# A change to a kernel

A Trainium2 kernel in raw Bass. Each change is traced through the code before it is run; then its result is given, and at the end why.

## The inputs

From the reference program:

~~~python
kernel_name = 'mk_vit_tower_cls_d2_tok_img768_r4_31c7b2'
~~~

The reference program's inputs, by name, type and shape:

~~~text
x: float32 [32, 3, 128, 128]
cls_tok: float32 [1, 1, 192]
L0_tok_a1_n1g: float32 [147]
L0_tok_a1_n1b: float32 [147]
L0_tok_a1_kqvw: float32 [147, 192]
L0_tok_a1_kqvb: float32 [192]
L0_tok_a1_projw: float32 [64, 64]
L0_tok_a1_projb: float32 [64]
L0_tok_a1_n2g: float32 [64]
L0_tok_a1_n2b: float32 [64]
L0_tok_a1_w1: float32 [64, 64]
L0_tok_a1_b1: float32 [64]
L0_tok_a1_w2: float32 [64, 64]
L0_tok_a1_b2: float32 [64]
L0_tok_a1_w: float32 [32, 64]
L0_tok_a2_n1g: float32 [576]
L0_tok_a2_n1b: float32 [576]
L0_tok_a2_kqvw: float32 [576, 192]
L0_tok_a2_kqvb: float32 [192]
L0_tok_a2_projw: float32 [64, 64]
L0_tok_a2_projb: float32 [64]
L0_tok_a2_n2g: float32 [64]
L0_tok_a2_n2b: float32 [64]
L0_tok_a2_w1: float32 [64, 64]
L0_tok_a2_b1: float32 [64]
L0_tok_a2_w2: float32 [64, 64]
L0_tok_a2_b2: float32 [64]
L0_tok_a2_w: float32 [32, 64]
L0_tok_proj_w: float32 [576, 192]
L0_tok_proj_b: float32 [192]
L0_attn_QW_w: float32 [192, 192]
L0_attn_QW_b: float32 [192]
L0_attn_KW_w: float32 [192, 192]
L0_attn_KW_b: float32 [192]
L0_attn_VW_w: float32 [192, 192]
L0_attn_VW_b: float32 [192]
L0_attn_OW_w: float32 [192, 192]
L0_attn_OW_b: float32 [192]
L0_ffn_ln1_g: float32 [192]
L0_ffn_ln1_b: float32 [192]
L0_ffn_qkv_w: float32 [576, 192]
L0_ffn_proj_w: float32 [192, 192]
L0_ffn_proj_b: float32 [192]
L0_ffn_ln2_g: float32 [192]
L0_ffn_ln2_b: float32 [192]
L0_ffn_gate_w: float32 [8, 192]
L0_ffn_gate_b: float32 [8]
L0_ffn_w1: float32 [8, 768, 192]
L0_ffn_b1: float32 [8, 768]
L0_ffn_w2: float32 [8, 192, 768]
L0_ffn_b2: float32 [8, 192]
L1_attn_A_w1: float32 [192, 384]
L1_attn_A_b1: float32 [384]
L1_attn_A_w2: float32 [384, 16]
L1_attn_A_b2: float32 [16]
L1_attn_B_w1: float32 [192, 384]
L1_attn_B_b1: float32 [384]
L1_attn_B_w2: float32 [384, 16]
L1_attn_B_b2: float32 [16]
L1_attn_C_w1: float32 [192, 384]
L1_attn_C_b1: float32 [384]
L1_attn_C_w2: float32 [384, 16]
L1_attn_C_b2: float32 [16]
L1_attn_d_w1: float32 [192, 192]
L1_attn_d_b1: float32 [192]
L1_attn_d_w2: float32 [192, 192]
L1_attn_d_b2: float32 [192]
L1_attn_D_param: float32 [192]
L1_attn_log_dt: float32 [192]
L1_ffn_Wg: float32 [8, 192]
L1_ffn_bg: float32 [8]
L1_ffn_W1: float32 [8, 469, 192]
L1_ffn_W2: float32 [8, 469, 192]
L1_ffn_W3: float32 [8, 192, 469]
~~~

## The kernel

This version passes the check below. Parts that the changes do not touch are left out, as marked.

~~~python
from contextlib import ExitStack
import concourse.bass as bass
from concourse import mybir
from concourse.alu_op_type import AluOpType as ALU
ACT = mybir.ActivationFunctionType
F32 = mybir.dt.float32
I32, U32 = mybir.dt.int32, mybir.dt.uint32
AX_X = mybir.AxisListType.X
PARTS = 128
BANK = 512
IMAGES, CHANNELS, SIDE = 32, 3, 128
EMB, FEATS = 64, 32
# ... lines 13 to 15 left out
def spread(ap, axis, n):
    shape = list(ap.shape)
    return ap.unsqueeze(axis).broadcast_to(shape[:axis] + [n] + shape[axis:])
def wait(eng, sem, n):
    if not isinstance(n, int) or n > 0:
        eng.wait_ge(sem, n)
class Stage:
    def __init__(self, nc, ctx, name):
        self.nc, self.ctx, self.name = nc, ctx, name
    def sbuf(self, name, shape, dtype=F32):
        return self.ctx.enter_context(self.nc.sbuf_tensor(f"{self.name}_{name}", shape, dtype))
    def psum(self):
        return self.ctx.enter_context(self.nc.psum_tensor(f"{self.name}_psum", [PARTS, 8 * BANK], F32))
    def sem(self, name):
        return self.nc.alloc_semaphore(name=f"{self.name}_{name}")
# ... lines 31 to 35 left out
class Later:
    KT = [(0, 128), (128, 128), (256, 128), (384, 128), (512, 65)]
    TAPS, DIM_IN = 9, 576
    def __init__(self, nc, ctx, src, w, pw, pb):
        self.nc, self.src, self.w, self.pw, self.pb = nc, src, w, pw, pb
        st = Stage(nc, ctx, "a2w")
        self.ident = st.sbuf("ident", [PARTS, PARTS])
# ... lines 43 to 50 left out
        self.X = [st.sbuf(f"X{p}", [PARTS, 4, self.DIM_IN]) for p in range(2)]
# ... lines 52 to 56 left out
        self.g2, self.n2b, self.b1r = (st.sbuf(n, [PARTS, 1]) for n in ("g2", "n2b", "b1r"))
# ... lines 58 to 72 left out
    def load(self, sp, step):
        w = self.w
        if step == 0:
            sp.wait_ge(self.s_clear, 7)
            for odd in range(2):
                p0, count = EMB * odd, self.TAPS // 2 + 1 - odd
# ... lines 79 to 84 left out
        elif step == 1:
            for half in range(2):
                p0 = EMB * half
# ... lines 88 to 93 left out
        else:
# ... lines 95 to 97 left out
            for odd in range(2):
                p0, count = EMB * odd, self.TAPS // 2 + 1 - odd
# ... lines 100 to 147 left out
def patches(nc, name, image, rows_c, dst, w, later):
    quads, tiles, steps = 2, 8, IMAGES
    KERN, MAIN, REM, SLOT = 147, 126, 21, 32
# ... lines 151 to 156 left out
    with ExitStack() as ctx:
        st = Stage(nc, ctx, name)
        ps = st.psum()
        ident = later.ident
        W = st.sbuf("W", [PARTS, COLS])
# ... lines 162 to 165 left out
        b1 = st.sbuf("b1", [PARTS, 1])
        b2 = st.sbuf("b2", [PARTS, EMB])
        mhalf = st.sbuf("mhalf", [PARTS, 8])
        epst = st.sbuf("eps", [PARTS, 8])
# ... lines 170 to 176 stand in the diff
            return each * (i - p + 2) // 2 if isinstance(i, int) else (i - p) * (each // 2) + each
        SPANS = ((2, 33), (0, 35), (0, 35), (0, 34))
        def copy(eng, i, p):
            eng.dma_start(dram(rows_c, i * IMG + 2 * LINE, [(SIDE, CHANNELS), (LINE, SIDE), (1, SIDE)]),
                          dram(image, i * (CHANNELS * SIDE * SIDE), [(SIDE * SIDE, CHANNELS), (SIDE, SIDE), (1, SIDE)])).then_inc(s["copied%d" % p], 16)
        def load(eng, i, p):
            wait(eng, s["norm"], i - 1)
            eng.sem_inc(s["load"], 1)
            eng.wait_ge(s["copied%d" % p], twice(16, i, p))
            eng.sem_inc(s["load"], 1)
            for ob, (x0, n) in enumerate(SPANS):
                eng.dma_start(X[p][32 * ob:32 * ob + 32, :, x0:x0 + n],
                              dram(rows_c, i * IMG + 32 * ob - 2 + x0, [(4 * LINE, 32), (SIDE, 21), (1, n)])).then_inc(s["x_in%d" % p], 16)
        with ExitStack() as ctx2:
            s2 = Stage(nc, ctx2, name + "_prep")
            s_w, s_v, s_id, s_ready, s_small, s_clear, s_mask, s_raw, s_gain, s_mean, s_wide, s_kq, s_kqs, s_feat, s_wb, s_b1, s_row, s_gb, s_pad = (
                s2.sem(n) for n in ("w", "v", "id", "ready", "small", "clear", "mask", "raw", "gain", "mean", "wide", "kq", "kqs", "feat", "wb", "b1", "row", "gb", "pad"))
            gb = s2.sbuf("gb", [2, KERN])
# ... lines 195 to 210 left out
            g2 = s2.sbuf("g2", [PARTS, 1])
# ... lines 212 to 216 left out
            def _(sp):
# ... lines 218 to 221 left out
                for ky in range(7):
                    for r in range(4 if ky == 6 else 1):
                        to = Wrem[SLOT * r + 1:SLOT * r + 1 + REM] if ky == 6 else W[REM * ky:REM * ky + REM]
# ... lines 225 to 229 left out
                for half_ in range(2):
                    p0 = EMB * half_
# ... lines 232 to 318 left out
            def _(pe):
# ... lines 320 to 333 left out
                nc.tensor.matmul(main, Call[0:SLOT, 0:MAIN], Wrem[0:SLOT, 0:3 * EMB], start=False, stop=True).then_inc(s_mean, 1)
                nc.tensor.matmul(rem, Crem[0:MAIN, :], W[0:MAIN, 0:3 * EMB], start=False, stop=False)
                nc.tensor.matmul(rem, Crem[0:SLOT, :], Wrem[0:SLOT, 0:3 * EMB], start=False, stop=True).then_inc(s_mean, 1)
# ... lines 337 to 341 left out
                for n, rows in enumerate((MAIN, PARTS)):
                    pe.wait_ge(s_kqs, n + 1)
                    nc.tensor.matmul(ps[0:rows, (5 + n) * BANK:(5 + n) * BANK + 2 * FEATS], WT[:, n, 0:rows], WB[:], start=True, stop=True).then_inc(s_feat, 1)
# ... lines 345 to 352 left out
        R = st.sbuf("R", [PARTS, tiles, SLOT])
# ... lines 354 to 358 left out
        sq = st.sbuf("sq", [PARTS, tiles, 2, EMB])
        xd = st.sbuf("xd", [PARTS, tiles, 2])
        v1 = [st.sbuf(f"v1{p}", [PARTS, tiles, EMB + 1]) for p in range(2)]
# ... lines 362 to 367 stand in the diff
        rden = st.sbuf("rden", [PARTS, 2, 4])
        y = st.sbuf("y", [PARTS, tiles, EMB])
        yb = st.sbuf("yb", [PARTS, tiles, EMB])
# ... lines 371 to 375 left out
        G = st.sbuf("G", [PARTS, tiles // 2, PARTS])
        O = [st.sbuf(f"O{p}", [PARTS, tiles, EMB]) for p in range(2)]
        BDz = later.BDz
# ... lines 379 to 386 stand in the diff
        def windows(p, r0, n):
            return bass.AP(X[p][:].tensor, 35 * r0, [list(X[p][:].ap[0]), [4, tiles], [35, n], [1, 7]])
        def live(i):
            return 0 <= i < steps if isinstance(i, int) else True
# ... lines 391 to 399 left out
        def upto(n):
            return min(n, steps) if isinstance(n, int) else n
        block = ctx.enter_context(nc.Block())
        @block.sync
        def _(sp):
# ... lines 405 to 410 left out
            def store(i, p):
                sp.wait_ge(s["fin"], i + 1)
                sp.sem_inc(s["load"], 1)
# ... lines 414 to 437 left out
        def _(pool):
# ... lines 439 to 449 left out
            nc.gpsimd.affine_select(out=mask[:], in_=mask[:], compare_op=ALU.is_ge, fill=0.0, base=SLOT - 1,
                                    pattern=[[SLOT, 4]], channel_multiplier=-1).then_inc(s["ones"], 1)
# ... lines 452 to 456 left out
            def body(t, p):
                l = t - 3
                if live(t):
# ... lines 460 to 463 left out
                    nc.gpsimd.tensor_tensor(R[:, :, 1:1 + REM].rearrange("p t (a b) -> p t a b", b=7), windows(p, 18, 3),
                                            spread(spread(rstd[:], 2, 3), 3, 7), ALU.mult).then_inc(s["tail"], 1)
                    wait(pool, s["tm0"], t)
                    wait(pool, s["tm1"], t)
                    nc.gpsimd.tensor_tensor(H[:].rearrange("p t (a b) -> p t a b", b=7), windows(p, 0, 18),
                                            spread(spread(rstd[:], 2, 18), 3, 7), ALU.mult).then_inc(s["norm"], 1)
                if live(l):
# ... lines 471 to 474 left out
                    nc.gpsimd.tensor_tensor(yb[:], y[:], spread(b2[:], 1, tiles), ALU.add).then_inc(s["yb"], 1)
                if isinstance(t, int) and t == 4:
                    later.clear(pool)
            schedule(pool, body, 3)
# ... lines 479 to 484 stand in the diff
                for j in range(tiles):
                    nc.vector.bn_stats(stats[:, j, :], window(p, j)).then_inc(s["stat"], 1)
            def aggregate(i):
                dve.wait_ge(s["stat"], tiles * (i + 1))
                wait(dve, s["eps1"], i)
                dve.sem_inc(s["gate"], 1)
                for j in range(tiles):
                    nc.vector.bn_aggr(mv[:, j, :], stats[:, j, :]).then_inc(s["aggr"], 1)
            def exponent(i, q):
                tl = slice(4 * q, 4 * q + 4)
                dve.wait_ge(s["sq%d" % q], i + 1)
                nc.vector.reduce_sum(xd[:, tl, :], sq[:, tl, :, :], axis=AX_X).then_inc(s["xd%d" % q], 1)
                dve.wait_ge(s["xd%d" % q], i + 1)
                wait(dve, s["exp"], i)
                dve.wait_ge(s["v%d" % q], i + 1)
                nc.vector.tensor_tensor(z[:, :, tl, :].rearrange("p a t f -> p t a f"), KQ[q][:, :, 3 * EMB:COLS].rearrange("p t (a f) -> p t a f", a=2),
                                        spread(xd[:, tl, :], 3, FEATS), ALU.subtract).then_inc(s["z%d" % q], 1)
            def keep_kp(i):
                dve.wait_ge(s["kp"], i + 1)
                wait(dve, s["num"], 2 * i)
                nc.vector.tensor_tensor(BD[:], spread(KP, 1, 4), spread(mask[:], 2, EMB + 1), ALU.mult).then_inc(s["kps"], 1)
            def attend(i, p):
                dve.wait_ge(s["num"], 2 * (i + 1))
                for b in range(2):
                    nc.vector.tensor_scalar(den[:, b, :], NUM[b][:, :, EMB], 1e-8 * FEATS, None, ALU.add).then_inc(s["den"], 1)
                dve.wait_ge(s["den"], 2 * (i + 1))
                nc.vector.reciprocal(rden[:], den[:]).then_inc(s["rden"], 1)
# ... lines 512 to 515 left out
                    nc.vector.tensor_tensor(y[:, 4 * b:4 * b + 4, :], NUM[b][:, :, 0:EMB], spread(rden[:, b, :], 2, EMB), ALU.mult).then_inc(s["ymul"], 1)
# ... lines 517 to 524 left out
                dve.sem_inc(s["gate"], 1)
# ... lines 526 to 559 left out
        def _(act):
# ... lines 561 to 566 left out
            def values(i, q, p):
# ... lines 568 to 570 left out
                if isinstance(i, int) and i == 0:
                    act.wait_ge(s["ones"], 3)
                nc.scalar.copy(v1[p][:, tl, 0:EMB], KQ[q][:, :, 2 * EMB:3 * EMB]).then_inc(s["v%d" % q], 1)
            def body(t, p):
                m, k, l, n = t - 1, t - 2, t - 3, t - 4
                if live(n):
                    act.wait_ge(s["m1"], n + 1)
                    wait(act, s["m2"], n)
                    nc.scalar.activation(G[:].rearrange("p t c -> p (t c)"), bank(0, half), ACT.Gelu, bias=b1[:, 0:1]).then_inc(s["gelu"], 1)
                if live(m):
                    values(m, 0, 1 - p)
# ... lines 582 to 595 stand in the diff
                    nc.scalar.copy(yT[:].rearrange("p t c -> p (t c)"), bank(7, half)).then_inc(s["yts"], 1)
                if live(t):
                    for q in range(quads):
                        act.wait_ge(s["tm%d" % q], t + 1)
                        wait(act, s["kq%d" % q], t)
                        nc.scalar.copy(hT[0:MAIN, q, :], ps[0:MAIN, q * BANK:(q + 1) * BANK]).then_inc(s["th%d" % q], 1)
                    act.wait_ge(s["tr"], t + 1)
                    nc.scalar.copy(RQ[:, 0:256], bank(3)[:, 0:256]).then_inc(s["rem"], 1)
                if live(m):
                    act.wait_ge(s["z0"], m + 1)
                    act.wait_ge(s["z1"], m + 1)
                    wait(act, s["kv"], m)
                    wait(act, s["qt"], m)
                    nc.scalar.activation(kpq[:].rearrange("p a t f -> p (a t f)"), z[:].rearrange("p a t f -> p (a t f)"), ACT.Exp).then_inc(s["exp"], 1)
            schedule(act, body, 4)
        @block.tensor
        def _(pe):
            def turn_tail(i):
                pe.wait_ge(s["tail"], i + 1)
                if isinstance(i, int) and i == 0:
                    pe.wait_ge(s["ones"], 4)
                wait(pe, s["z0"], i)
# ... lines 618 to 630 left out
            def add_tails(i, tiles_):
                for q, r in tiles_:
                    last = nc.tensor.matmul(KQ[q][:, r, :], RQ[SLOT * r:SLOT * r + SLOT, PARTS * q:PARTS * q + PARTS],
                                            Wrem[SLOT * r:SLOT * r + SLOT, :], start=True, stop=False)
# ... lines 635 to 639 left out
            def first_half(i):
                pe.wait_ge(s["rem"], i + 1)
                wait(pe, s["z0"], i)
                wait(pe, s["z1"], i)
# ... lines 644 to 650 left out
                add_mains(i, ((0, 1), (0, 3))).then_inc(s["kq0"], 1)
            def last_mains(i):
                add_mains(i, ((1, 2), (1, 0))).then_inc(s["kq1"], 1)
            def keys_values(i, p):
# ... lines 655 to 662 stand in the diff
                for q in range(quads):
                    last = nc.tensor.transpose(bank(7)[:, 256 + PARTS * q:256 + PARTS * q + PARTS],
                                               kpq[:, 1, 4 * q:4 * q + 4, :].rearrange("p t f -> p (t f)"), ident[:])
                last.then_inc(s["qt"], 1)
            def project_keys(i):
                pe.wait_ge(s["kvs"], i + 1)
                nc.tensor.matmul(KP, kvT[:].rearrange("p r f -> p (r f)"), projw1[:], start=True, stop=True).then_inc(s["kp"], 1)
            def numerators(i):
                pe.wait_ge(s["kps"], i + 1)
                pe.wait_ge(s["rq"], i + 1)
                wait(pe, s["yts"], i)
                for q in range(quads):
                    nc.tensor.matmul(NUM[q].rearrange("p t c -> p (t c)"), RQ[:, 256 + PARTS * q:256 + PARTS * q + PARTS], BD[:].rearrange("p r c -> p (r c)"),
                                     start=True, stop=True).then_inc(s["num"], 1)
            def turn_y(i):
                pe.wait_ge(s["norm2"], i + 1)
                pe.wait_ge(s["rq"], upto(i + 2))
# ... lines 680 to 683 left out
            def mlp1(i):
# ... lines 685 to 688 left out
                nc.tensor.matmul(bank(0, half), w1[:], yT[:].rearrange("p t c -> p (t c)"), start=True, stop=True).then_inc(s["m1"], 1)
# ... lines 690 to 697 left out
            def body(t, p):
# ... lines 699 to 716 left out
                    second_half(t - 1)
                if live(t):
                    turn_main(t, 0)
                if live(t - 2):
# ... lines 721 to 726 stand in the diff
                        pe.wait_ge(s["z1"], steps)
                    later.tensor(pe, ps, t - steps - 1)
            schedule(pe, body, 5)
DIM, SEQ, HALF = 192, 65, 96
TOKENS = IMAGES * SEQ
TILE, NTILE = 104, 20
def tokens(nc, later, dst, h0, cls):
    tiles, steps, width = 4, IMAGES // 2, 577
    dim, COLS = 576, 256
    KT = later.KT
# ... lines 737 to 740 left out
    with ExitStack() as ctx:
        st = Stage(nc, ctx, "a2")
        ps = st.psum()
        ident, W, PW, projw1, w1, w2, b1, b2 = later.ident, later.W, later.PW, later.projw1, later.w1, later.w2, later.b1, later.b2
        projb, mask, mhalf, epst, X = later.projb, later.mask, later.mhalf, later.epst, later.X
# ... lines 746 to 752 left out
        v1 = st.sbuf("v1", [PARTS, tiles, EMB + 1])
        z = st.sbuf("z", [PARTS, 2, tiles, FEATS])
        kpq = st.sbuf("kpq", [PARTS, 2, tiles, FEATS])
        kvT = st.sbuf("kvT", [EMB + 1, 4, FEATS])
        Q = st.sbuf("Q", [PARTS, PARTS])
        BD = st.sbuf("BD", [PARTS, 4, EMB + 1])
        den, rden = st.sbuf("den", [PARTS, tiles]), st.sbuf("rden", [PARTS, tiles])
        vp, y, yb = st.sbuf("vp", [PARTS, tiles, EMB]), st.sbuf("y", [PARTS, tiles, EMB]), st.sbuf("yb", [PARTS, tiles, EMB])
# ... lines 761 to 773 left out
        def bank(b, n=BANK):
            return ps[:, b * BANK:b * BANK + n]
        KQ = ps[:, 2 * BANK:4 * BANK].rearrange("p (t c) -> p t c", c=COLS)
        KV, KP = ps[0:EMB + 1, 6 * BANK:6 * BANK + 2 * FEATS], ps[:, 6 * BANK + 64:6 * BANK + 64 + EMB + 1]
        NUM = ps[:, 6 * BANK + 192:6 * BANK + 192 + 4 * (EMB + 1)].rearrange("p (t c) -> p t c", c=EMB + 1)
        PM = ps[:, BANK + PARTS:BANK + PARTS + DIM]
        def live(i):
            return 0 <= i < steps
# ... lines 782 to 852 left out
                nc.gpsimd.tensor_tensor(yb[:], y[:], spread(b2[:], 1, tiles), ALU.add).then_inc(s["yb"], 1)
# ... lines 854 to 874 left out
                dve.sem_inc(s["gate"], 1)
# ... lines 876 to 898 left out
                nc.vector.tensor_scalar(den[:], NUM[:, :, EMB], 1e-8 * FEATS, None, ALU.add).then_inc(s["den"], 1)
# ... lines 900 to 904 left out
                nc.vector.tensor_tensor(y[:], NUM[:, :, 0:EMB], spread(rden[:], 2, EMB), ALU.mult).then_inc(s["ymul"], 1)
# ... lines 906 to 917 left out
                dve.sem_inc(s["gate"], 1)
# ... lines 919 to 1030 left out
        def _(pe):
            def turn(i, k):
# ... lines 1033 to 1057 left out
                c0, rows = KT[k]
# ... lines 1059 to 1085 left out
                nc.tensor.transpose(bank(7)[:, 256:256 + PARTS], kpq[:, 1, :, :].rearrange("p t f -> p (t f)"), ident[:]).then_inc(s["qt"], 1)
# ... lines 1087 to 1092 left out
                nc.tensor.matmul(KP, kvT[:].rearrange("p r f -> p (r f)"), projw1[:], start=True, stop=True).then_inc(s["kp"], 1)
# ... lines 1094 to 1100 left out
                nc.tensor.matmul(NUM.rearrange("p t c -> p (t c)"), Q[:], BD[:].rearrange("p t c -> p (t c)"), start=True, stop=True).then_inc(s["num"], 1)
# ... lines 1102 to 1115 left out
                nc.tensor.matmul(bank(0, half), w1[:], yT[:].rearrange("p t c -> p (t c)"), start=True, stop=True).then_inc(s["m1"], 1)
# ... lines 1117 to 1194 left out
def attention(nc, name, src, raw, rows, known, stats, w, second):
    HG = 6
    with ExitStack() as ctx:
        st = Stage(nc, ctx, name)
        ident = st.sbuf("ident", [PARTS, PARTS])
# ... lines 1200 to 1207 left out
        with ExitStack() as ctx2:
            s2 = Stage(nc, ctx2, name + "_prep")
            ps = s2.psum()
            xT = s2.sbuf("xT", [HALF + 1, 2, TOKENS])
            xn = s2.sbuf("xn", [TILE, NTILE, DIM])
# ... lines 1213 to 1216 left out
            s_w, s_mask, s_own, s_t, s_ts, s_b, s_c, s_g, s_qk, s_e, s_v, s_vs = (
# ... lines 1218 to 1327 left out
        with ExitStack() as ctx2:
            s2 = Stage(nc, ctx2, name + "_images")
            ps = s2.psum()
            PAIRS, MAIN, SLOTS = IMAGES // 2, SEQ - 1, HEADS
# ... lines 1332 to 1503 left out
class NormedColumns:
    BANKS = 2
    PER = 4
    COPIES = 2 * (NTILE // PER)
    PIECES = [(0, 4), (4, 12), (12, 20)]
    def __init__(self, nc, st, ps, src, rows, xT, ident, xn, affine=None, raw=None, known=None, halves=True):
        self.nc, self.ps, self.src, self.rows, self.xT, self.ident, self.xn = nc, ps, src, rows, xT, ident, xn
        self.affine, self.raw, self.rounds = affine, raw, 2 if raw is not None else 1
        self.known, self.halves = known, halves
# ... lines 1513 to 1516 left out
        self.gb = st.sbuf("norm_gb", [HALF, 2, 2])
        self.loaded, self.gains, self.ident_done, self.consts, self.stat, self.moment, self.root, self.normed, self.in_psum, self.turned = (
            st.sem("norm_" + n) for n in ("loaded", "gains", "ident", "consts", "stat", "moment", "root", "normed", "in_psum", "turned"))
# ... lines 1520 to 1532 left out
        for to in (self.xT if self.halves else None, other):
# ... lines 1534 to 1541 left out
    def normalise(self, dve, meanwhile=None):
        nc, rows, tmp = self.nc, self.rows, self.tmp
        if self.src is not None:
            dve.wait_ge(self.loaded, 16)
        for r in range(self.rounds):
# ... lines 1547 to 1558 left out
            to = self.xn if r == self.rounds - 1 else rows
            for n, (a, b) in enumerate(self.PIECES):
                dve.wait_ge(self.root, len(self.PIECES) * r + n + 1)
                for i in range(a, b):
                    nc.vector.tensor_scalar(to[:, i, :], frm[:, i, :], tmp[:, 0, i:i + 1], self.rstd[:, i:i + 1], ALU.subtract, ALU.mult).then_inc(self.normed, 1)
    def turn(self, pe, then=None):
        for n in range(self.COPIES):
            g, kb = n // 2, n % 2
            wait(pe, self.turned, n - self.BANKS + 1)
            for j in range(self.PER):
                tile = self.PER * g + j
                pe.wait_ge(self.normed, NTILE * (self.rounds - 1) + tile + 1)
                c = (1 + n % self.BANKS) * BANK + TILE * j
                if self.halves:
                    last = self.nc.tensor.transpose(self.ps[0:HALF, c:c + TILE], self.xn[:, tile, HALF * kb:HALF * kb + HALF], self.ident[0:TILE, 0:TILE])
# ... lines 1574 to 1581 stand in the diff
        if then:
            then(self.COPIES // 2 - 1)
    def copy(self, act):
        if self.affine:
            act.wait_ge(self.gains, 64)
# ... lines 1587 to 1599 stand in the diff
    NL1 = 11
    SPAN = SEQ + 1
    COLS = IMAGES * SPAN
    HCOLS = COLS // 2
# ... lines 1604 to 1611 left out
    with ExitStack() as ctx:
        st = Stage(nc, ctx, name)
        ident = st.sbuf("ident", [PARTS, PARTS])
# ... lines 1615 to 1620 left out
        s_rep = st.sem("rep")
        with ExitStack() as ctx2:
            s2 = Stage(nc, ctx2, name + "_mlp")
            xT = s2.sbuf("xT", [HALF + 1, 2, TOKENS])
# ... lines 1625 to 1638 left out
            xn = s2.sbuf("xn", [TILE, NTILE, DIM])
            ps = s2.psum()
            norm = NormedColumns(nc, s2, ps, None, rows, xT, ident, xn, known=known)
            s_w, s_l1, s_act, s_l2, s_e2, s_sc, s_dt, s_c, s_edge, s_one, s_dtr, s_sel, s_exp, s_cl, s_ln, s_gain, s_skip = (
# ... lines 1643 to 1724 left out
            def l1(ft):
                return (PARTS * ft, PARTS) if ft < 9 else (9 * PARTS + HALF * (ft - 9), HALF)
            @block.tensor
            def _(pe):
# ... lines 1729 to 1746 left out
                for g in range(groups):
                    for ft in range(NL1):
                        c0, rows_ = l1(ft)
# ... lines 1750 to 1760 left out
            def _(act):
# ... lines 1762 to 1767 left out
                def evacuate2(g):
# ... lines 1769 to 1771 left out
                    for i, (_, slot, _) in enumerate(slots):
                        p = slice(32 * slot, 32 * slot + STATE)
                        got = ps[p, 4 * BANK:4 * BANK + GROUP].rearrange("p (i c) -> p i c", c=SEQ)
# ... lines 1775 to 1801 left out
        with ExitStack() as ctx2:
# ... lines 1803 to 1805 left out
            X = [s2.sbuf(f"X{p}", [PARTS, HCOLS]) for p in range(2)]
# ... lines 1807 to 1810 left out
            s_e, s_coef, s_x, s_scan, s_prod, s_acc, s_ev, s_lay, s_ld = (
# ... lines 1812 to 1893 left out
        with ExitStack() as ctx2:
            s2 = Stage(nc, ctx2, name + "_last")
            ps = s2.psum()
            s_t, s_res = s2.sem("t"), s2.sem("res")
# ... lines 1898 to 1917 left out
def experts(nc, name, rows, base, h_out, known, stats, xs, ys, w, gated):
# ... lines 1919 to 1927 left out
    XW = 2 * DIM if gated else DIM
    with ExitStack() as ctx:
        st = Stage(nc, ctx, name)
# ... lines 1931 to 1934 left out
        ident = st.sbuf("ident", [PARTS, PARTS])
# ... lines 1936 to 1939 left out
        with ExitStack() as ctx2:
            s2 = Stage(nc, ctx2, name + "_route")
            xT = s2.sbuf("xT", [TILE, 2, TOKENS])
            xn = s2.sbuf("xn", [TILE, NTILE, DIM])
# ... lines 1944 to 1975 left out
            flatT = xT[:].rearrange("p a c -> p (a c)")
# ... lines 1977 to 1981 left out
            s_g, s_keep, s_zero, s_gt, s_gts, s_lg, s_cst, s_v, s_oh, s_rank, s_slot, s_exp, s_inv, s_up = (
                s2.sem(n) for n in ("g", "keep", "zero", "gt", "gts", "lg", "cst", "v", "oh", "rank", "slot", "exp", "inv", "up"))
            parts1 = 2 if gated else 1
            raw1 = [s2.sbuf(f"raw1{p}", [PARTS, parts1, nft, DIM]) for p in range(2)]
            raw2 = [s2.sbuf(f"raw2{p}", [HALF, 2, hidden]) for p in range(2)]
            s_in = [s2.sem(f"in{p}") for p in range(2)]
            s_b, s_t, s_e, s_gate, s_free = s2.sem("b"), s2.sem("t"), s2.sem("e"), s2.sem("gate"), s2.sem("free")
            whole = hidden // PARTS
            left = hidden - whole * PARTS
            jobs = []
            for part in range(parts1):
                for kb in range(2):
                    for f0 in range(0, nft, 4):
                        jobs.append((1, part, kb, fts[f0:f0 + 4]))
            for f0, (c0, k) in enumerate(fts):
                jobs.append((2, f0, 0, [(c0, k)]))
# ... lines 1998 to 2013 left out
            def _(sp):
# ... lines 2015 to 2038 left out
                if not gated:
                    sp.wait_ge(s_b, 32)
# ... lines 2041 to 2058 left out
                norm.roots(pool)
            @block.tensor
            def _(pe):
                def body(e, p):
                    pe.wait_ge(s_in[p], 16 * ndma * (e - p + 2) // 2 if isinstance(e, int) else (e - p) * (8 * ndma) + 16 * ndma)
                    for n, (kind, a, kb, ts) in enumerate(jobs):
                        wait(pe, s_e, njobs * e + n - (nbanks - 1))
                        if gated and kind == 1 and kb:
# ... lines 2067 to 2079 stand in the diff
                                last = nc.tensor.transpose(ps[0:k, b + HALF * h:b + HALF * h + HALF], raw2[p][:, h, c0:c0 + k], ident[0:HALF, 0:HALF])
                        last.then_inc(s_t, 1)
                pe.wait_ge(norm.ident_done, 2)
                pe.wait_ge(s_g, 32)
# ... lines 2084 to 2086 left out
                last.then_inc(s_gt, 1)
                first_experts(body)
                pe.wait_ge(s_gts, 1)
                def logits(g):
                    pe.wait_ge(norm.turned, 2 * (g + 1))
                    for i in range(norm.PER * g, norm.PER * (g + 1)):
                        for kb in range(2):
                            last = nc.tensor.matmul(ps[0:TILE, 2 * EXPERTS + EXPERTS * i:2 * EXPERTS + EXPERTS * i + EXPERTS],
                                                    xT[0:HALF + kb, kb, TILE * i:TILE * i + TILE], GT[0:HALF + kb, kb, :], start=(kb == 0), stop=(kb == 1))
                    last.then_inc(s_lg, 1)
                norm.turn(pe, logits)
                def rank():
                    pe.wait_ge(s_oh, 1)
                    pe.wait_ge(s_up, 2)
                    pe.wait_ge(norm.turned, norm.COPIES)
# ... lines 2102 to 2112 left out
            def _(dve):
# ... lines 2114 to 2180 left out
                got = ps[:, 2 * BANK:2 * BANK + ntiles]
                if gated:
                    nc.vector.tensor_copy(source[:], got)
                    link(nc.vector.tensor_scalar(away[:], got, 0.0, float(ROWS), ALU.is_equal, ALU.mult))
                    link(nc.vector.tensor_tensor(away[:], away[:], got, ALU.add))
                    nc.vector.tensor_scalar(target[:], away[:], -1.0, None, ALU.add)
                else:
                    link(nc.vector.tensor_copy(target[:], got))
# ... lines 2189 to 2195 left out
            def _(act):
                def body(e, p):
                    for n, (kind, a, kb, ts) in enumerate(jobs):
                        act.wait_ge(s_t, njobs * e + n + 1)
                        b = (3 + n % nbanks) * BANK
                        if kind == 1:
                            c0 = a * hidden + ts[0][0]
# ... lines 2203 to 2209 stand in the diff
                            else:
                                to = W1[0:HALF, kb, bass.ds(e, 1), c0:c0 + k].rearrange("p a c -> p (a c)")
                                nc.scalar.copy(to, ps[0:HALF, b:b + k]).then_inc(s_e, 1)
                        else:
                            k = ts[0][1]
                            to = W2[0:k, a, bass.ds(e, 1), :].rearrange("p a c -> p (a c)")
                            nc.scalar.copy(to, ps[0:k, b:b + DIM]).then_inc(s_e, 1)
                norm.ones(act)
                first_experts(body)
                norm.copy(act)
# ... lines 2220 to 2225 left out
        with ExitStack() as ctx2:
            s2 = Stage(nc, ctx2, name + "_tiles")
            ps = s2.psum()
            RING = 4
            X = [s2.sbuf(f"X{p}", [PARTS, XW]) for p in range(RING)]
            XT = [s2.sbuf(f"XT{p}", [PARTS if gated else HALF + 1, 2, PARTS]) for p in range(2)]
            GT = [s2.sbuf(f"GT{p}", [PARTS, nft, PARTS]) for p in range(2)]
            mine = [s2.sbuf(f"mine{p}", [HALF + 1, 2, hidden] if direct else [PARTS, cut]) for p in range(RING)]
            G = None if direct else s2.sbuf("G", [PARTS, hidden])
            act_out = s2.sbuf("act_out", [PARTS, hidden]) if gated else G
            Y = [s2.sbuf(f"Y{p}", [PARTS, DIM]) for p in range(2)]
            gb = s2.sbuf("gb", [HALF, 2, 2])
# ... lines 2238 to 2245 stand in the diff
                return ps[0:HALF, PARTS * kb:PARTS * kb + PARTS]
            def across(f, n):
                return ps[:, BANK + PARTS * f:BANK + PARTS * (f + n)]
            def hid(c):
# ... lines 2250 to 2255 left out
            def live(i):
                return 0 <= i < ntiles if isinstance(i, int) else True
# ... lines 2258 to 2265 left out
            def landed(t, n):
                return 16 * (t // RING + 1) if isinstance(t, int) else (t - n) * (16 // RING) + 16
# ... lines 2268 to 2294 left out
            def _(pool):
                def gather(t):
                    if t < ntiles:
                        wait(pool, s_y if gated else s_xt, t - RING + 1)
                        nc.gpsimd.indirect_dma_start(out=X[t % RING][:], out_offset=None, in_=dram(xs, 0, [(XW, TOKENS + 1), (1, XW)]),
                                                     in_offset=bass.IndirectOffsetOnAxis(ap=source[:, t:t + 1], axis=0)).then_inc(s_in[t % RING], 16)
                def scatter(t):
                    pool.wait_ge(s_y, t + 1)
                    wait(pool, s_out[(t - 1) % 2], 16 * ((t + 1) // 2))
                    if gated:
                        nc.gpsimd.indirect_dma_start(out=h_out, out_offset=bass.IndirectOffsetOnAxis(ap=target[:, t:t + 1], axis=0),
                                                     in_=Y[t % 2][:], in_offset=None, bounds_check=TOKENS - 1, oob_is_err=False).then_inc(s_out[t % 2], 16)
                    else:
                        nc.gpsimd.indirect_dma_start(out=dram(ys, 0, [(DIM, ROWS + TOKENS + 1), (1, DIM)]),
                                                     out_offset=bass.IndirectOffsetOnAxis(ap=target[:, t:t + 1], axis=0),
# ... lines 2310 to 2317 left out
            @block.tensor
            def _(pe):
                def turn(t, n):
# ... lines 2321 to 2329 stand in the diff
                    last.then_inc(s_xt, 1)
                def second(k, p):
                    e = expert(pe, k)
                    if direct:
                        pe.wait_ge(s_g1, 2 * k + 2)
                    else:
                        pe.wait_ge(s_gts, 2 * k + 2)
                    wait(pe, s_y, k - 1)
                    for f, (c0, w_) in enumerate(fts):
                        last = nc.tensor.matmul(made(p), GT[p][0:w_, f, :], W2[0:w_, f, bass.ds(e, 1), :].rearrange("p a c -> p (a c)"),
                                                start=(f == 0), stop=(f == nft - 1))
                    last.then_inc(s_l2, 1)
                def body_direct(t, n):
# ... lines 2343 to 2346 left out
                    if live(m):
                        q = (n - 1) % RING
                        pe.wait_ge(s_mine[q], 2 * landed(m, q))
                        pe.wait_ge(s_xts, m + 1)
                        wait(pe, s_g1, 2 * (m - 1))
                        for f in range(nft):
# ... lines 2353 to 2355 left out
                            if f in (3, nft - 1):
                                last.then_inc(s_l1, 1)
                    if live(k):
                        second(k, p)
                def body_turned(t, n):
# ... lines 2361 to 2364 left out
                    if live(m):
                        pe.wait_ge(s_g, gper * t)
                        wait(pe, s_gts, 2 * m)
                        for f, (c0, k) in enumerate(fts):
                            last = nc.tensor.transpose(ps[0:k, BANK + PARTS * f:BANK + PARTS * f + PARTS], G[:, c0:c0 + k], ident[:])
                        last.then_inc(s_gt, 1)
                    if live(t):
                        e = expert(pe, t)
                        pe.wait_ge(s_xts, t + 1)
                        wait(pe, s_g1, t if gated else 2 * t)
                        if gated:
                            wait(pe, s_g2, t)
# ... lines 2377 to 2382 stand in the diff
                    if live(m):
                        second(m, 1 - p)
                schedule(pe, body_direct if direct else body_turned)
            @block.scalar
            def _(act):
                if not gated:
                    act.wait_ge(s_gb, 64)
                def body_direct(t, n):
                    p = n % 2
                    m = t - 1
                    if live(m):
                        wait(act, s_l2, m - 1)
                        for c, (f, w_) in enumerate(((0, 4), (4, nft - 4))):
                            act.wait_ge(s_l1, 2 * m + c + 1)
                            nc.scalar.activation(GT[1 - p][:, f:f + w_, :].rearrange("p f c -> p (f c)"), hidT(1 - p, f, w_), ACT.Gelu).then_inc(s_g1, 1)
# ... lines 2398 to 2403 stand in the diff
                        nc.scalar.copy(GT[1 - p][:, 4:, :].rearrange("p f c -> p (f c)"), across(4, nft - 4)).then_inc(s_gts, 1)
                    if live(t):
                        for c in range(1 if gated else 2):
                            act.wait_ge(s_l1, 2 * t + c + 1)
                            if c == 0:
                                wait(act, s_g2 if gated else s_gt, t)
                            nc.scalar.activation(act_out[:, cut * c:cut * c + cut], hid(c), ACT.Silu if gated else ACT.Gelu).then_inc(s_g1, 1)
                schedule(act, body_direct if direct else body_turned)
            @block.vector
            def _(dve):
                if not gated:
                    for p in range(2):
                        nc.vector.memset(XT[p][HALF:HALF + 1, :, :], 1.0)
                    dve.wait_ge(s_gb, 64)
                def columns(t, p):
# ... lines 2419 to 2425 stand in the diff
                    last.then_inc(s_xts, 1)
                def finish(k, n):
                    p = n % 2
                    if not gated:
                        e = expert(dve, k)
                    dve.wait_ge(s_l2, k + 1)
                    if not isinstance(k, int) or k >= 2:
                        dve.wait_ge(s_out[p], 16 * (k // 2) if isinstance(k, int) else (k - p) * 8)
                    if gated:
                        nc.vector.tensor_tensor(Y[p][:], made(p), X[n][:, DIM:2 * DIM], ALU.add).then_inc(s_y, 1)
                    else:
                        nc.vector.tensor_tensor(Y[p][:], made(p), B2[:, bass.ds(e, 1), :].rearrange("p a c -> p (a c)"), ALU.add).then_inc(s_y, 1)
                def body(t, n):
# ... lines 2439 to 2442 left out
                    if live(m) and not direct:
                        dve.wait_ge(s_gt, t)
                        wait(dve, s_l2, m - 1)
                        if gated:
                            nc.vector.tensor_copy(GT[1 - p][:, 0:3, :].rearrange("p f c -> p (f c)"), across(0, 3)).then_inc(s_gts, 1)
                            w_ = fts[3][1]
                            nc.vector.tensor_copy(GT[1 - p][0:w_, 3, :], ps[0:w_, BANK + 3 * PARTS:BANK + 4 * PARTS]).then_inc(s_gts, 1)
                        else:
                            nc.vector.tensor_copy(GT[1 - p][:, 0:4, :].rearrange("p f c -> p (f c)"), across(0, 4)).then_inc(s_gts, 1)
# ... lines 2452 to 2490 left out
        return nc.dram_tensor(name, shape, F32, kind="Internal").ap()
# ... lines 2492 to 2537 left out
~~~

## The check

Each version is built for the chip and then run in the instruction-level simulator with its race detector on. The run must end, and the outputs must be finite and agree with the reference within bounds. A version can fail by a data race, a semaphore race, a deadlock, NaN or inf, wrong values, a read of memory that it has not written, or a refusal by the build. The simulator fills memory that was never written with NaN and refuses most reads of bytes that still belong to an earlier tile.

## Change 1, to the kernel above

~~~diff
--- before.py
+++ after.py
@@ -170,7 +170,7 @@
         X = [st.sbuf(f"X{p}", [PARTS, 21, 35]) for p in range(2)]
         names = ("x_in0", "x_in1", "out0", "out1", "copied0", "copied1", "border", "edge", "zero", "ones", "load", "gate",
                  "stat", "aggr", "eps1", "rstd1", "tail", "norm", "tr", "tm0", "tm1", "rem", "th0", "th1", "tails", "kq0", "kq1",
-                 "sq0", "sq1", "v0", "v1", "xd0", "xd1", "z0", "z1", "exp", "kv", "kvs", "qt", "rq", "kp", "kps", "num", "den", "rden", "ymul", "y", "yb",
+                 "sq0", "sq1", "v0", "v1", "xd0", "xd1", "z0", "z1", "exp", "kv", "kvp", "ke", "kvs", "same", "qt", "rq", "kp", "kps", "num", "den", "rden", "ymul", "y", "yb",
                  "stat2", "aggr2", "eps2", "rstd2", "norm2", "yt", "yts", "m1", "gelu", "m2", "fin")
         s = {n: st.sem(n) for n in names}
         def twice(each, i, p):
@@ -362,6 +362,9 @@
         z = st.sbuf("z", [PARTS, 2, tiles, FEATS])
         kpq = st.sbuf("kpq", [PARTS, 2, tiles, FEATS])
         kvT = st.sbuf("kvT", [EMB + 1, 4, FEATS])
+        kvP = st.sbuf("kvP", [PARTS, EMB + 1])
+        one = st.sbuf("one", [PARTS, FEATS])
+        same = st.sbuf("same", [PARTS, 4, FEATS])
         BD = st.sbuf("BD", [PARTS, 4, EMB + 1])
         mask = st.sbuf("mask", [PARTS, 4])
         den = st.sbuf("den", [PARTS, 2, 4])
@@ -379,8 +382,8 @@
         def bank(b, n=BANK):
             return ps[:, b * BANK:b * BANK + n]
         KQ = [ps[:, (2 + 2 * q) * BANK:(4 + 2 * q) * BANK].rearrange("p (t c) -> p t c", c=COLS) for q in range(quads)]
-        KV, KP = ps[0:EMB + 1, 6 * BANK:6 * BANK + FEATS], ps[:, 6 * BANK + 64:6 * BANK + 64 + EMB + 1]
-        NUM = [ps[:, 6 * BANK + 192:6 * BANK + 192 + 4 * (EMB + 1)].rearrange("p (t c) -> p t c", c=EMB + 1),
+        KV, KE, KP = ps[:, 6 * BANK:6 * BANK + EMB + 1], ps[0:EMB + 1, 6 * BANK:6 * BANK + PARTS], ps[:, 6 * BANK + 128:6 * BANK + 128 + EMB + 1]
+        NUM = [ps[:, 6 * BANK + 200:6 * BANK + 200 + 4 * (EMB + 1)].rearrange("p (t c) -> p t c", c=EMB + 1),
                ps[:, 7 * BANK:7 * BANK + 4 * (EMB + 1)].rearrange("p (t c) -> p t c", c=EMB + 1)]
         def window(p, j):
             return X[p][:, :, 4 * j:4 * j + 7]
@@ -479,6 +482,9 @@
         @block.vector
         def _(dve):
             dve.wait_ge(s["ones"], 7)
+            nc.vector.reduce_sum(one[:], ident[:].rearrange("p (r f) -> p f r", f=FEATS), axis=AX_X).then_inc(s["same"], 1)
+            dve.wait_ge(s["same"], 1)
+            nc.vector.tensor_copy(same[:], spread(one[:], 1, 4)).then_inc(s["same"], 1)
             def statistics(i, p):
                 wait(dve, s["aggr"], tiles * i)
                 dve.wait_ge(s["x_in%d" % p], twice(16 * IN_DMAS, i, p))
@@ -582,14 +588,18 @@
                     squares(m, 0)
                 if live(k):
                     act.wait_ge(s["kv"], k + 1)
-                    wait(act, s["kp"], k)
-                    nc.scalar.copy(kvT[:], spread(KV, 1, 4)).then_inc(s["kvs"], 1)
+                    wait(act, s["ke"], k)
+                    nc.scalar.copy(kvP[:], KV).then_inc(s["kvp"], 1)
                     act.wait_ge(s["qt"], k + 1)
                     wait(act, s["num"], 2 * k)
                     nc.scalar.copy(RQ[:, 256:256 + PARTS * quads], bank(7)[:, 256:256 + PARTS * quads]).then_inc(s["rq"], 1)
                 if live(m):
                     squares(m, 1)
                     values(m, 1, 1 - p)
+                if live(k):
+                    act.wait_ge(s["ke"], k + 1)
+                    wait(act, s["kp"], k)
+                    nc.scalar.copy(kvT[:].rearrange("p r f -> p (r f)"), KE).then_inc(s["kvs"], 1)
                 if live(l):
                     act.wait_ge(s["yt"], l + 1)
                     wait(act, s["m1"], l)
@@ -655,8 +665,14 @@
                 pe.wait_ge(s["exp"], i + 1)
                 wait(pe, s["ymul"], 2 * i - 1)
                 for j in range(tiles):
-                    last = nc.tensor.matmul(KV, v1[p][:, j, :], kpq[:, 0, j, :], start=(j == 0), stop=(j == tiles - 1))
+                    r = j % 4
+                    last = nc.tensor.matmul(KV[SLOT * r:SLOT * r + SLOT, :], kpq[:, 0, j, :], v1[p][:, j, :], start=(j < 4), stop=(j >= 4))
                 last.then_inc(s["kv"], 1)
+            def sum_keys(i):
+                pe.wait_ge(s["kvp"], i + 1)
+                if isinstance(i, int) and i == 0:
+                    pe.wait_ge(s["same"], 2)
+                nc.tensor.matmul(KE, kvP[:], same[:].rearrange("p r f -> p (r f)"), start=True, stop=True).then_inc(s["ke"], 1)
             def turn_queries(i):
                 pe.wait_ge(s["exp"], i + 1)
                 wait(pe, s["ymul"], 2 * i)
@@ -721,6 +737,8 @@
                     turn_queries(t - 2)
                 if live(t - 1):
                     last_mains(t - 1)
+                if live(t - 2):
+                    sum_keys(t - 2)
                 if isinstance(t, int) and steps + 1 <= t < steps + 4:
                     if t == steps + 1:
                         pe.wait_ge(s["z0"], steps)
@@ -1574,8 +1592,7 @@
                 elif kb == 0:
                     last = self.nc.tensor.transpose(self.ps[:, c:c + TILE], self.xn[:, tile, 0:PARTS], self.ident[0:TILE, 0:TILE])
                 else:
-                    self.nc.tensor.transpose(self.ps[0:EMB, c:c + TILE], self.xn[:, tile, PARTS:DIM], self.ident[0:TILE, 0:TILE])
-                    last = self.nc.tensor.matmul(self.ps[EMB:PARTS, c:c + TILE], self.xn[:, tile, PARTS:DIM], self.ident[0:TILE, 0:TILE], start=True, stop=True)
+                    last = self.nc.tensor.transpose(self.ps[0:EMB, c:c + TILE], self.xn[:, tile, PARTS:DIM], self.ident[0:TILE, 0:TILE])
             last.then_inc(self.in_psum, 1)
             if then and kb == 1 and g >= 1:
                 then(g - 1)
@@ -1587,13 +1604,16 @@
         for n in range(self.COPIES):
             g, kb = n // 2, n % 2
             act.wait_ge(self.in_psum, n + 1)
-            rows = HALF if self.halves else PARTS
+            rows = HALF if self.halves else EMB if kb else PARTS
             out = self.xT[0:rows, kb, self.PER * TILE * g:self.PER * TILE * (g + 1)]
             got = self.ps[0:rows, (1 + n % self.BANKS) * BANK:(1 + n % self.BANKS) * BANK + self.PER * TILE]
             if self.affine:
                 self.nc.scalar.activation(out, got, ACT.Identity, scale=self.gb[:, 0, kb:kb + 1], bias=self.gb[:, 1, kb:kb + 1]).then_inc(self.turned, 1)
             else:
-                self.nc.scalar.copy(out, got).then_inc(self.turned, 1)
+                last = self.nc.scalar.copy(out, got)
+                if kb and not self.halves:
+                    last = self.nc.scalar.copy(self.xT[EMB:PARTS, kb, self.PER * TILE * g:self.PER * TILE * (g + 1)], got)
+                last.then_inc(self.turned, 1)
 def state_space(nc, name, rows, known, stats, gains, bandc, w):
     GROUP = 4 * SEQ
     groups = TOKENS // GROUP
@@ -2067,13 +2087,9 @@
                             pe.sem_inc(s_free, 1)
                         b = (3 + n % nbanks) * BANK
                         if kind == 1:
-                            p0, m0, m1 = (EMB * a * kb, PARTS * kb, DIM if kb else PARTS) if gated else (0, HALF * kb, HALF * kb + HALF)
+                            m0, m1 = (PARTS * kb, DIM if kb else PARTS) if gated else (HALF * kb, HALF * kb + HALF)
                             for f, (c0, k) in enumerate(ts):
-                                to, part = ps[p0:p0 + m1 - m0, b + PARTS * f:b + PARTS * f + k], raw1[p][0:k, a, c0 // PARTS, m0:m1]
-                                if p0:
-                                    last = nc.tensor.matmul(to, part, ident[0:k, 0:k], start=True, stop=True)
-                                else:
-                                    last = nc.tensor.transpose(to, part, ident[0:k, 0:k])
+                                last = nc.tensor.transpose(ps[0:m1 - m0, b + PARTS * f:b + PARTS * f + k], raw1[p][0:k, a, c0 // PARTS, m0:m1], ident[0:k, 0:k])
                         else:
                             c0, k = ts[0]
                             for h in range(2):
@@ -2203,7 +2219,7 @@
                             k = sum(x[1] for x in ts)
                             if gated and kb:
                                 to = W1r[EMB * a:EMB * a + EMB, bass.ds(e, 1), 0:k].rearrange("p a c -> p (a c)")
-                                nc.scalar.copy(to, ps[EMB * a:EMB * a + EMB, b:b + k]).then_inc(s_e, 1)
+                                nc.scalar.copy(to, ps[0:EMB, b:b + k]).then_inc(s_e, 1)
                             elif gated:
                                 to = W1[:, bass.ds(e, 1), c0:c0 + k].rearrange("p a c -> p (a c)")
                                 nc.scalar.copy(to, ps[:, b:b + k]).then_inc(s_e, 1)
@@ -2238,8 +2254,8 @@
             s_in = [s2.sem(f"in{p}") for p in range(RING)]
             s_mine = [s2.sem(f"mine{p}") for p in range(RING)]
             s_out = [s2.sem(f"out{p}") for p in range(2)]
-            s_gb, s_xt, s_xts, s_l1, s_g1, s_g2, s_gt, s_gts, s_l2, s_y = (
-                s2.sem(n) for n in ("gb", "xt", "xts", "l1", "g1", "g2", "gt", "gts", "l2", "y"))
+            s_gb, s_xt, s_xts, s_xu, s_l1, s_g1, s_g2, s_gt, s_gts, s_l2, s_y = (
+                s2.sem(n) for n in ("gb", "xt", "xts", "xu", "l1", "g1", "g2", "gt", "gts", "l2", "y"))
             s_g = s_g2 if gated else s_g1
             gper = 1 if gated else 2
             def turned(kb):
@@ -2321,9 +2337,9 @@
                     pe.wait_ge(s_in[n], landed(t, n))
                     wait(pe, s_xts, t)
                     if gated:
+                        wait(pe, s_xu, t)
                         nc.tensor.transpose(ps[:, 0:PARTS], X[n][:, 0:PARTS], ident[:])
-                        nc.tensor.transpose(ps[0:EMB, PARTS:2 * PARTS], X[n][:, PARTS:DIM], ident[:])
-                        last = nc.tensor.matmul(ps[EMB:PARTS, PARTS:2 * PARTS], X[n][:, PARTS:DIM], ident[:], start=True, stop=True)
+                        last = nc.tensor.transpose(ps[0:EMB, 7 * BANK:7 * BANK + PARTS], X[n][:, PARTS:DIM], ident[:])
                     else:
                         for kb in range(2):
                             last = nc.tensor.transpose(turned(kb), X[n][:, HALF * kb:HALF * kb + HALF], ident[:])
@@ -2377,6 +2393,7 @@
                         for c in range(2):
                             nc.tensor.matmul(hid(c), XT[p][:, 0, :], W1[:, bass.ds(e, 1), cut * c:cut * c + cut].rearrange("p a c -> p (a c)"), start=True, stop=False)
                         pe.wait_ge(s_mine[n], landed(t, n))
+                        pe.wait_ge(s_xu, t + 1)
                         for c in range(2):
                             p0 = EMB * c
                             nc.tensor.matmul(hid(c), XT[p][p0:p0 + EMB, 1, :], mine[n][p0:p0 + EMB, :], start=False, stop=True).then_inc(s_l1, 1)
@@ -2398,6 +2415,12 @@
                 def body_turned(t, n):
                     p = n % 2
                     m = t - 1
+                    if live(t) and gated:
+                        act.wait_ge(s_xt, t + 1)
+                        wait(act, s_l1, 2 * (t - 1))
+                        for p0 in (0, EMB):
+                            last = nc.scalar.copy(XT[p][p0:p0 + EMB, 1, :], ps[0:EMB, 7 * BANK:7 * BANK + PARTS])
+                        last.then_inc(s_xu, 1)
                     if live(m) and nft > 4:
                         act.wait_ge(s_gt, t)
                         wait(act, s_l2, m - 1)
@@ -2419,7 +2442,7 @@
                     dve.wait_ge(s_xt, t + 1)
                     wait(dve, s_l1, 2 * (t - 1))
                     if gated:
-                        last = nc.vector.tensor_copy(XT[p][:].rearrange("p k c -> p (k c)"), ps[:, 0:2 * PARTS])
+                        last = nc.vector.tensor_copy(XT[p][:, 0, :], ps[:, 0:PARTS])
                     else:
                         for kb in range(2):
                             last = nc.vector.tensor_scalar(XT[p][0:HALF, kb, :], turned(kb), gb[:, 0, kb:kb + 1], gb[:, 1, kb:kb + 1], ALU.mult, ALU.add)
~~~

### Trace

1. Hunks in order.
- `names`: semaphores `kvp`, `ke`, `same` added.
- SBUF `kvP` [128,65], `one` [128,32], `same` [128,4,32], in all 260+128+512 = 900 bytes per partition.
- Bank 6: `KV` on 128 partitions, columns 0:65; `KE` on 65 partitions, columns 0:128; `KP` at 128:193; `NUM[0]` at 200:460.
- DVE prologue builds `one` and `same`.
- ACT: `kvP` copy in the old place, `kvT` copy later.
- PE: `keys_values` into four quadrants; new `sum_keys` after `last_mains`.
- `NormedColumns`: one 64-row transpose, two copies.
- Experts route: 64-row transposes at partition 0; `W1r` copy from `ps[0:EMB]`.
- Experts tiles: semaphore `xu`; second half of the columns goes through bank 7 and ACT; DVE copies only half 0.

2. Does the new arithmetic give the same `kvT`? For j, `kpq[:, 0, j, :]` is [128,32] stationary and `v1[p][:, j, :]` is [128,65] moving, so the output is [32,65], the shape of `KV[SLOT*r:SLOT*r+SLOT, :]`. j=0 and j=4 meet at partitions 0-31, j=3 and j=7 at 96-127. `one[p,f]` sums `ident[p, 32r+f]` over r: 1 where p mod 32 = f. `KE[c,(r',f)]` = sum over r of `kvP[32r+f, c]`, the full sum over eight tiles, repeated four times. `kvT[:].rearrange("p r f -> p (r f)")` is [65,128], as `KE` is. Values agree.

3. Do the start flags destroy a partial sum? Order is j=0..7, with `start=(j < 4)`. The Trainium skill's PSUM page puts the zero region at the bank times the written quadrants, so j=1 clears quadrant 1 only. At j=4 quadrant 0 still has its bits at columns 0:65, so it adds. `KP` and `NUM[0]` are each single start/stop matmuls, so losing their bits costs nothing. An output at partition 96 with 32 columns is one of the four column tile positions.

4. `KE` lies over `KV`: is each overwrite ordered? Image 0: `kv` reaches 1, ACT copies `KV`, `kvp` becomes 1; `sum_keys(0)` waits `kvp` ≥ 1. Then `ke`=1, ACT copies `KE`, `kvs`=1, and `project_keys(0)` waits for that. Image 1: `keys_values` waits `ymul` ≥ 1, which is the y product of `NUM[0]` for image 0; it follows `num`, `kps`, `kp`, `kvs` of image 0. The `KE` read is therefore over. Image 31 waits `ymul` ≥ 61, with the same chain.

5. Bank 6 has several users; does another engine meet the new accesses? While ACT reads `KV` or `KE` of image i, DVE's reads of `NUM[0]` for i-1 ended by `ymul` 2i-1, and its `KP` read for i needs `kp` i+1, after `kvs`. The PE's next bank-6 write is `project_keys(i)`, behind `kvs`. `turn_queries` is in bank 7. `NUM[0]` ends at 460, below 512, and `KP` ends at 193, below 200. No pair is left free.

6. SBUF reuse. `kvP` for image k: `wait(act, s["ke"], k)` shows the k-1 matmul has read it. `kvT`: `wait(act, s["kp"], k)` moved with its copy. `same`: DVE waits 1 between its two writes, and PE waits 2 on image 0. `ident` served the preparation before this block, and DVE first waits `ones` ≥ 7. The later images follow the first on PE.

7. Can the order PE and ACT now use lock? In body t PE issues `turn_queries(t-2)`, `last_mains(t-1)`, `sum_keys(t-2)`. ACT issues `kvp(t-2)`, `rq(t-2)`, `squares(m, 1)`, `values(m, 1, ...)`, then waits `ke`. Everything ACT wants before `ke` is issued on PE before `sum_keys`, and from ACT `sum_keys` wants only `kvp`, which is earlier on ACT. What of `project_keys`? Its call is in lines 699 to 716, not printed. `numerators(i)` needs `rq(i)`, produced after the end-of-body `turn_queries(i)`, hence it belongs to the next trip; the printed lines do not fix where `project_keys` stands. If it stood as image t-2 ahead of `sum_keys`, it would lock; nothing printed shows that. At t = steps+1, `sum_keys(31)` precedes `later.tensor`, so the last image is served too.

8. `NormedColumns`: `rows` is 64 for kb=1 without halves, and two ACT copies fill 0:64 and 64:128 from `got`. One increment sits on the second; the ScalarE queue is strict FIFO per the skill's PSUM page, so it covers both. Would the affine branch leave 64:128 unwritten? Only with `affine` and `halves=False` together. The printed construction, and `xT` with 97 or 104 rows, use halves; no printed caller combines the two.

9. Route: for a=1, kb=1 the transpose output is [64,k] at `ps[0:64, b+128f]`, and ACT writes `W1r[64:128]` from `ps[0:EMB]`. Both operands have 64 partitions, starting at quadrants 0 and 2. `s_t` and `s_e` counts are unchanged. The non-gated slices keep `HALF * kb`.

10. Tiles, gated. t=0: `turn` writes bank 0 and bank 7, `xt`=1; DVE fills `XT[0][:, 0, :]`, ACT fills both halves of `XT[0][.., 1, :]`, `xu`=1; PE waits `xu` ≥ 1 before its `mine` matmuls. t=1: `wait(pe, s_xu, t)` ensures ACT has left bank 7. t=2: ACT waits `l1` ≥ 2, both products of tile 0, before rewriting `XT[0]`. Middle trips repeat this. The guard `live(t)` ends both sides together.

11. Could the ACT order lock there? ACT body t comes after the Silu of t-1, which needs `l1` 2(t-1)+1 from PE body t-1 and `g2` t-1 from DVE. PE body t issues `turn`, the G transposes (wait `s_g` ≥ t), then L1. DVE's gate product follows Silu t-1, so no cycle appears. The four unprinted lines at the head of `body_turned` fit p, m and `turn(t, n)`.

12. Is bank 7 free there? `turned` is bank 0, and `across` for four chunks is bank 1. The definitions of `hid` and `made` are left out, so a clash cannot be read either way.

13. Growth of 900 bytes per partition is small and the total cannot be formed. Counts, shapes and waits close on the printed lines. The riskiest new access is `sum_keys` writing over `KV`; `pe.wait_ge(s["kvp"], i + 1)` closes it, with `ymul` guarding the next image. The unprinted `project_keys` position and bank 7 remain as risk. The forecast is a pass.

Verdict before the run: it passes the check (chance of passing: 77 in 100).

### Result

The version passed the check. It also gave the right result on a Trainium2 chip.

## Why change 1 passed

A near version failed with a data race:

~~~text
PsumBankConflict: PSUM bank conflict (core 0): Activation READ(glu_tiles_psum) and the earlier DVE READ(glu_tiles_psum) both use PSUM bank 0, partitions 0-31, and nothing orders them: the earlier instruction is DVE instruction #3083 and engine Activation is only synchronized with DVE instructions through #3081.
Prior Instruction I-17929 : DVE TensorCopy out=[dt.float32@glu_tiles_XT0_set+128:[[256, 64], [1, 128]]] in=[dt.float32@glu_tiles_psum_set+128:[[4096, 64], [1, 128]]]  update:S[glu_tiles_xts]++1
[cut]
~~~

From that version to this one:

~~~diff
--- before.py
+++ after.py
@@ -2006,5 +2006,5 @@
             raw2 = [s2.sbuf(f"raw2{p}", [HALF, 2, hidden]) for p in range(2)]
             s_in = [s2.sem(f"in{p}") for p in range(2)]
-            s_b, s_t, s_e, s_gate = s2.sem("b"), s2.sem("t"), s2.sem("e"), s2.sem("gate")
+            s_b, s_t, s_e, s_gate, s_free = s2.sem("b"), s2.sem("t"), s2.sem("e"), s2.sem("gate"), s2.sem("free")
             whole = hidden // PARTS
             left = hidden - whole * PARTS
@@ -2084,4 +2084,6 @@
                     for n, (kind, a, kb, ts) in enumerate(jobs):
                         wait(pe, s_e, njobs * e + n - (nbanks - 1))
+                        if gated and kind == 1 and kb:
+                            pe.sem_inc(s_free, 1)
                         b = (3 + n % nbanks) * BANK
                         if kind == 1:
@@ -2338,5 +2340,5 @@
                         wait(pe, s_xu, t)
                         nc.tensor.transpose(ps[:, 0:PARTS], X[n][:, 0:PARTS], ident[:])
-                        last = nc.tensor.transpose(ps[0:EMB, PARTS:2 * PARTS], X[n][:, PARTS:DIM], ident[:])
+                        last = nc.tensor.transpose(ps[0:EMB, 7 * BANK:7 * BANK + PARTS], X[n][:, PARTS:DIM], ident[:])
                     else:
                         for kb in range(2):
@@ -2417,5 +2419,7 @@
                         act.wait_ge(s_xt, t + 1)
                         wait(act, s_l1, 2 * (t - 1))
-                        nc.scalar.copy(XT[p][EMB:PARTS, 1, :], ps[0:EMB, PARTS:2 * PARTS]).then_inc(s_xu, 1)
+                        for p0 in (0, EMB):
+                            last = nc.scalar.copy(XT[p][p0:p0 + EMB, 1, :], ps[0:EMB, 7 * BANK:7 * BANK + PARTS])
+                        last.then_inc(s_xu, 1)
                     if live(m) and nft > 4:
                         act.wait_ge(s_gt, t)
@@ -2439,6 +2443,5 @@
                     wait(dve, s_l1, 2 * (t - 1))
                     if gated:
-                        nc.vector.tensor_copy(XT[p][:, 0, :], ps[:, 0:PARTS])
-                        last = nc.vector.tensor_copy(XT[p][0:EMB, 1, :], ps[0:EMB, PARTS:2 * PARTS])
+                        last = nc.vector.tensor_copy(XT[p][:, 0, :], ps[:, 0:PARTS])
                     else:
                         for kb in range(2):
~~~

The new place that could most easily break is the gated tile turn, where two engines now empty the transposed columns. DVE runs `nc.vector.tensor_copy(XT[p][:, 0, :], ps[:, 0:PARTS])` and ACT runs its two copies. Both start on `s_xt` at t + 1, and neither waits for the other.

They hold because the second transpose goes to `ps[0:EMB, 7 * BANK:7 * BANK + PARTS]`: DVE reads bank 0 and ACT reads bank 7. PE overwrites them only after `wait(pe, s_xts, t)` and `wait(pe, s_xu, t)`.

The near version put that transpose at `ps[0:EMB, PARTS:2 * PARTS]`, in bank 0. DVE copied it into `XT[p][0:EMB, 1, :]` while ACT copied it into `XT[p][EMB:PARTS, 1, :]`. The message names the DVE side: I-17929, offset 128, 64 partitions, updating `glu_tiles_xts`. The ACT instruction is cut; it is likely that ACT copy.

The deciding rule is in the message and in the Trainium skill's PSUM page: two engines may not access one bank and quadrant unordered, two reads included. The `s_free` hunks do not touch this pair. The old code had only DVE read both halves, so no such pair existed.

The trace in hindsight. The forecast was right. Step 10 decided the tile part with its counts (`xu` 1 at t=1, `l1` 2 at t=2), which recount correctly, but it never asked whether ACT and DVE read one bank, although steps 1 and 10 both place ACT's read in bank 7.

Step 5 is false in "The PE's next bank-6 write is `project_keys(i)`": while ACT reads `KV`, the next one is `sum_keys(i)`, behind `kvp`, as step 4 has it.

Step 13 ranks `sum_keys` riskiest; the near run points at the ACT and DVE reads.

Step 7 rested on the unprinted `project_keys` call and `squares`, step 8 on unprinted callers, step 12 on the unprinted `hid` and `made`. The pass settles these doubts for the simulator, and the correct chip run agrees.

To carry over. When a copy out of PSUM is split between ScalarE and VectorE, check that the two sources lie in different banks or quadrants, or that a wait orders them; two unordered reads of one bank and quadrant already conflict.
